# A change to a kernel

A Trainium2 kernel in raw Bass. Each change is traced through the code before it is run; then its result is given, and at the end why.

## The inputs

From the reference program:

~~~python
kernel_name = 'mk_vit_tower_cls_d2_tok_img512_r4_6244b1'
~~~

The reference program's inputs, by name, type and shape:

~~~text
x: float32 [32, 3, 64, 64]
cls_tok: float32 [1, 1, 128]
L0_tok_W: float32 [128, 768]
L0_tok_b: float32 [128]
L0_attn_wq: complex64 [8, 16, 16]
L0_attn_wk: complex64 [8, 16, 16]
L0_attn_wv: complex64 [8, 16, 16]
L0_attn_w1: complex64 [128, 128]
L0_attn_w2: complex64 [128, 128]
L0_attn_gn_scale: float32 [128]
L0_attn_gn_bias: float32 [128]
L0_ffn_gate_w: float32 [8, 128]
L0_ffn_gate_b: float32 [8]
L0_ffn_sw1: float32 [2, 512, 128]
L0_ffn_sb1: float32 [2, 512]
L0_ffn_sw2: float32 [2, 128, 512]
L0_ffn_sb2: float32 [2, 128]
L0_ffn_rw1: float32 [8, 512, 128]
L0_ffn_rb1: float32 [8, 512]
L0_ffn_rw2: float32 [8, 128, 512]
L0_ffn_rb2: float32 [8, 128]
L1_attn_w_qkv: float32 [128, 1536]
L1_attn_b_qkv: float32 [1536]
L1_attn_th1: float32 [8, 8]
L1_attn_th2: float32 [8, 8]
L1_attn_w_out: float32 [512, 128]
L1_attn_b_out: float32 [128]
L1_ffn_Wg: float32 [128, 32]
L1_ffn_W1: float32 [32, 128, 128]
L1_ffn_b1: float32 [32, 128]
L1_ffn_W2: float32 [32, 128, 128]
L1_ffn_b2: float32 [32, 128]
~~~

## The kernel

This version passes the check below. Parts that the changes do not touch are left out, as marked.

~~~python
from contextlib import ExitStack
import numpy as np
import concourse.bass as bass
from concourse import mybir
F32 = mybir.dt.float32
I32 = mybir.dt.int32
U32 = mybir.dt.uint32
F32R = mybir.dt.float32r
BF16 = mybir.dt.bfloat16
ALU = mybir.AluOpType
ACT = mybir.ActivationFunctionType
AX = mybir.AxisListType
B, S, D = 32, 17, 128
T = B * S
IMGS = 7
GT = IMGS * S
G = -(-T // GT)
# ... lines 18 to 24 left out
HALF = T // 2
HC = 4
EM = 32
CAP = int(np.ceil(1.25 * 2 * T / EM))
SLOTS = CAP + CAP % 2
CHUNK = 8
QS = EM // CHUNK
CW = CHUNK * SLOTS
PAIR = 2 * SLOTS
# ... lines 34 to 37 left out
def rows(g):
    return min(GT, T - g * GT)
def cols(g):
    return slice(g * GT, g * GT + rows(g))
def build(nc, dram, out):
    with ExitStack() as ctx:
        def sb(name, shape, dt=F32):
            return ctx.enter_context(nc.sbuf_tensor(name, shape, dt))
        def sb_in(scope, name, shape, dt=F32):
            return scope.enter_context(nc.sbuf_tensor(name, shape, dt))
        def sem(name):
            return ctx.enter_context(nc.semaphore(name))
        ps = ctx.enter_context(nc.psum_tensor("ps", [128, 8, 512], F32))
# ... lines 51 to 53 left out
        iota = sb("iota", [GT, EM])
# ... lines 55 to 69 left out
        router_w = sb("router_w", [128, EM])
        before = sb("before", [GT, GT])
        ones = sb("ones", [GT, GT])
        slot_row = sb("slot_row", [GT, SLOTS])
        slot_col = sb("slot_col", [PAIR, 1])
        pair_sel = sb("pair_sel", [EM, EM // 2, PAIR], BF16)
        own_row = sb("own_row", [2 * CHUNK, CHUNK])
        ones_r = sb("ones_r", [2 * CHUNK, 128], F32R)
        moe_b1 = sb("moe_b1", [128, EM])
        moe_b2 = sb("moe_b2", [EM, D])
        h = sb("h", [GT, G, D])
        xn = sb("xn", [GT, G, D])
        xT = sb("xT", [128, T])
        bn = sb("bn", [GT, G, 6])
        mv = sb("mv", [GT, G, 2])
        ln_var = sb("ln_var", [GT, G])
        ln_tmp = sb("ln_tmp", [GT, G])
# ... lines 87 to 93 stand in the diff
        r_max = sb("r_max", [GT, G])
        r_sum = sb("r_sum", [GT, G])
        weight = sb("weight", [GT, G, EM])
        w_rows = sb("w_rows", [GT, G, WR], F32R)
        w_rowsT = sb("w_rowsT", [WR, T], F32R)
        weightT = sb("weightT", [EM, T])
        fallback = sb("fallback", [GT, G])
        kept = sb("kept", [GT, G])
# ... lines 102 to 110 left out
        slots = sb("slots", [GT, G, EM])
# ... lines 112 to 118 left out
        slotT = sb("slotT", [EM, T], BF16)
        x_hi = sb("x_hi", [GT, G, D], F32R)
        x_lo = sb("x_lo", [GT, G, D], F32R)
        buf = sb("buf", [128, 2, CW + 2 * SLOTS])
        pre = sb("pre", [128, CW])
        wrow = sb("wrow", [2 * CHUNK, 2, CW], F32R)
        back = sb("back", [PAIR, 8, T], F32R)
        yT = sb("yT", [128, T])
        w_hl = sb("w_hl", [GT, G * QS, 2 * CHUNK], F32R)
        with ExitStack() as retention:
            patchesT = sb_in(retention, "patchesT", [128, KC, T])
# ... lines 130 to 136 left out
            kT = sb_in(retention, "kT", [128, 2, T])
            qab = sb_in(retention, "qab", [128, 4, T])
# ... lines 139 to 148 left out
            zT = sb_in(retention, "zT", [128, T])
# ... lines 150 to 170 left out
        disp = sb("disp", [GT, 2, G, CW], F32R)
        mhid = sb("mhid", [128, QS, CHUNK // 2, 3 * SLOTS])
        o_hi = sb("o_hi", [PAIR, QS, 4 * D], F32R)
        o_lo = sb("o_lo", [PAIR, QS, 4 * D], F32R)
# ... lines 175 to 209 left out
        weight_ready = sem("weight_ready")
        w_turned = sem("w_turned")
        wT_ready = sem("wT_ready")
# ... lines 213 to 253 left out
        slots_ready = sem("slots_ready")
        gaps_zero = sem("gaps_zero")
        x_split = sem("x_split")
        w_split = sem("w_split")
        onehot_ready = sem("onehot_ready")
        gather_done = sem("gather_done")
        buf_ready = sem("buf_ready")
        wrow_done = sem("wrow_done")
# ... lines 262 to 267 stand in the diff
        mout_lo = sem("mout_lo")
        spread_done = sem("spread_done")
        back_ready = sem("back_ready")
        combined = sem("combined")
        yT_ready = sem("yT_ready")
        y_turned = sem("y_turned")
        result_ready = sem("result_ready")
        stored = sem("stored")
        blk = ctx.enter_context(nc.Block())
        def here(eng, *names):
            for n in names:
                eng.wait_ge(loaded[n], 16)
        def halves(ap):
            return ap.rearrange("p (a n) -> p a n", a=2)
# ... lines 282 to 312 left out
            sp.wait_ge(stored, 16 * G)
        @blk.gpsimd
        def _(pool):
            def load(name, dst, src):
                pool.dma_start(dst, src).then_inc(loaded[name], 16)
            nc.gpsimd.memset(h[:, G - 1, :], 0.0)
            nc.gpsimd.memset(vg[:, G - 1, :], 0.0)
# ... lines 320 to 326 stand in the diff
            load("embed_rows", embed_rows[:], dram["embed_rows"])
            load("embed_ind", embed_ind[:], dram["embed_ind"])
            load("sign", sign[:], dram["sign"])
            load("gn_scale", gn_scale[:], dram["gn_scale"].partition_broadcast(GT))
            load("gn_bias", gn_bias[:], dram["gn_bias"].partition_broadcast(GT))
            load("gate_w", gate_w[:], dram["gate_w"])
            load("gate_b", gate_b[:], dram["gate_b"].partition_broadcast(GT))
# ... lines 334 to 348 left out
            load("moe_b1", moe_b1[:], dram["moe_b1"])
            load("moe_b2", moe_b2[:], dram["moe_b2"])
            for name, tile in (("slot_row", slot_row), ("slot_col", slot_col), ("pair_sel", pair_sel),
                               ("own_row", own_row)):
                load(name, tile[:], dram[name])
            pool.wait_ge(gexp_ready, 1)
            nc.gpsimd.tensor_scalar(gate[:], gate[:], 1.0, None, ALU.add).then_inc(gexp1_ready, 1)
            pool.wait_ge(grecip_ready, 1)
            nc.gpsimd.tensor_tensor(gate[:], gate[:], vg[:, :, 2 * D:3 * D], ALU.mult).then_inc(pool_step, 1)
            pool.wait_ge(pool_step, 1)
            here(pool, "gn_scale", "gn_bias")
            nc.gpsimd.tensor_tensor(gate_s[:], gate[:], gn_scale[:].unsqueeze(1).to_broadcast([GT, G, D]),
                                    ALU.mult).then_inc(gates_ready, 1)
            nc.gpsimd.tensor_tensor(gate_o[:], gate[:], gn_bias[:].unsqueeze(1).to_broadcast([GT, G, D]),
                                    ALU.mult).then_inc(gates_ready, 1)
            def split_w1(e, slot, w_use, reuse):
# ... lines 365 to 367 left out
                nc.gpsimd.tensor_tensor(w1_hi[slot][:], w1_slot[slot][:], one[:].to_broadcast([128, FF]),
                                        ALU.mult).then_inc(w1_hi_ready, 1)
                pool.wait_ge(w1_hi_ready, e + 1)
                nc.gpsimd.tensor_tensor(w1_lo[slot][:], w1_slot[slot][:], w1_hi[slot][:].bitcast(F32),
                                        ALU.subtract).then_inc(w1_split, 1)
            def split_w2(e, slot, w_use, spent):
                pool.wait_ge(w2_loaded[slot], w_use)
                if spent is not None:
                    pool.wait_ge(down_done, spent)
                nc.gpsimd.tensor_tensor(w2_hi[slot][:], w2_slot[slot][:],
                                        one[:].unsqueeze(2).to_broadcast([128, FC, D]), ALU.mult).then_inc(w2_hi_ready, 1)
                pool.wait_ge(w2_hi_ready, e + 1)
                nc.gpsimd.tensor_tensor(w2_lo[slot][:], w2_slot[slot][:], w2_hi[slot][:].bitcast(F32),
                                        ALU.subtract).then_inc(w2_split, 1)
# ... lines 382 to 385 left out
            here(pool, "own_sel")
# ... lines 387 to 389 left out
            nc.gpsimd.tensor_tensor(mix_w[:].rearrange("p h g m -> p (h g) m"),
                                    th1[:].unsqueeze(2).to_broadcast([GT, H * H, S]),
                                    sel_m[:].unsqueeze(1).to_broadcast([GT, H * H, S]),
                                    ALU.mult).then_inc(mixw_ready, 1)
            nc.gpsimd.tensor_tensor(mix2_w[:].rearrange("p c h m -> p (c h) m"),
                                    th2[:].rearrange("p c h -> p (c h)").unsqueeze(2).to_broadcast([HC * S, 2 * H, S]),
                                    sel_m[0:HC * S].unsqueeze(1).to_broadcast([HC * S, 2 * H, S]),
                                    ALU.mult).then_inc(mixw_ready, 1)
            for p in range(2):
                pool.wait_ge(hid_hi_ready, p + 1)
                nc.gpsimd.tensor_tensor(hid_lo[:, 0, 2 * p:2 * p + 2, :], hid[:, 0, 2 * p:2 * p + 2, :],
                                        hid_hi[:, 0, 2 * p:2 * p + 2, :].bitcast(F32),
                                        ALU.subtract).then_inc(hid_lo0_ready, 1)
# ... lines 403 to 413 left out
            nc.gpsimd.memset(mhid[:], 0.0).then_inc(gaps_zero, 1)
            pool.wait_ge(x_split, 1)
            nc.gpsimd.tensor_tensor(x_lo[:], xn[:], x_hi[:].bitcast(F32), ALU.subtract).then_inc(x_split, 1)
        @blk.scalar
        def _(act):
            def turn_out(layer):
                for g in range(G):
                    act.wait_ge(xn_turned, layer * G + g + 1)
                    nc.scalar.copy(xT[:, cols(g)], ps[:, 5 + g % 2, 0:rows(g)]).then_inc(xT_ready, 1)
            turn_out(0)
            here(act, "sign")
            for u in range(6):
# ... lines 426 to 428 left out
                if kind == 0:
                    nc.scalar.copy(halves(kT[:, j, :]), src).then_inc(proj_out, 1)
# ... lines 431 to 433 left out
                else:
                    nc.scalar.mul(halves(qab[:, 2 * j + 1, :]), src, -1.0).then_inc(proj_out, 1)
            act.wait_ge(zeroed, 1)
            for g in range(G):
                act.wait_ge(vg_done, g + 1)
                nc.scalar.copy(vg[0:rows(g), g, :], ps[0:rows(g), 4 + g % 4, 0:3 * D]).then_inc(vg_out, 1)
# ... lines 440 to 448 left out
            for g in range(G):
                act.wait_ge(z_turned, g + 1)
                nc.scalar.copy(zT[:, cols(g)], ps[:, 5 + g % 2, 0:rows(g)]).then_inc(zT_ready, 1)
            turn_out(1)
            act.wait_ge(shifted, 1)
            nc.scalar.activation(probs[:, :, 0:ER], probs[:, :, 0:ER], ACT.Exp).then_inc(exp_ready, 1)
            def gelus(e, parity, split=None, spent=None):
                for c in range(FC):
                    act.wait_ge(up_done, e * FC + (c + 1))
                    if split is not None and c % 2 == 0:
                        act.wait_ge(split[0], split[1] + c // 2)
                    nc.scalar.activation(halves(hid[:, parity, c]), ps[:, 2 * (c % 2):2 * (c % 2) + 2, 0:HALF],
                                         ACT.Gelu, bias=b1_cols[:, bass.ds(e * FC + c, 1)]).then_inc(hid_ready, 1)
                    if c % 2:
                        act.wait_ge(hid_ready, e * FC + (c + 1))
                        if spent is not None:
                            act.wait_ge(down_done, spent)
                        nc.scalar.copy(hid_hi[:, parity, c - 1:c + 1, :],
                                       hid[:, parity, c - 1:c + 1, :]).then_inc(hid_hi_ready, 1)
            here(act, "b1_cols")
            gelus(0, 0)
            for g in range(G):
                act.wait_ge(w_turned, g + 1)
                nc.scalar.copy(w_rowsT[:, cols(g)], ps[0:WR, 4 + g % 4, 0:rows(g)]).then_inc(wT_ready, 1)
# ... lines 473 to 479 left out
            here(act, "b_qk")
            for u in range(8):
                act.wait_ge(qk_done, u + 1)
                dst = qT[:, u, :] if u < 4 else k1T[:, u - 4, :]
                nc.scalar.activation(halves(dst), ps[:, 2 * (u % 2):2 * (u % 2) + 2, 0:HALF], ACT.Identity,
                                     bias=b_qk[:, u:u + 1]).then_inc(qk_out, 1)
            for i in range(G + 2):
                if 0 <= i - 1 < G:
                    g = i - 1
                    act.wait_ge(p_turned, g + 1)
                    nc.scalar.copy(pT[:, g % 2, :, 0:rows(g)],
                                   ps[0:HC * S, 5, 0:256].rearrange("p (c n) -> p c n", c=2)[:, :, 0:rows(g)]
                                   ).then_inc(pT_ready, 1)
                if 0 <= i - 2 < G:
                    g = i - 2
                    n = rows(g)
                    for p in range(2):
                        act.wait_ge(attn_turned, 2 * g + p + 1)
                        nc.scalar.copy(attnT[0:n, g % 2, p, :, 0:n],
# ... lines 499 to 504 left out
                if 0 <= i - 2 < G:
                    g = i - 2
                    act.wait_ge(pv_done, g + 1)
                    nc.scalar.copy(aoT[:, g % 2, :, 0:rows(g)],
                                   ps[:, 3, 0:4 * GT].rearrange("p (c n) -> p c n", c=4)[:, :, 0:rows(g)]
                                   ).then_inc(ao_ready, 1)
            turn_out(3)
            nc.scalar.copy(x_hi[:], xn[:]).then_inc(x_split, 1)
            act.wait_ge(shifted, 2)
# ... lines 514 to 531 stand in the diff
        def _(dve):
            steps = [0]
            def step(ins):
                steps[0] += 1
                ins.then_inc(dve_step, 1)
                dve.wait_ge(dve_step, steps[0])
            def rsqrt(out_, var, tmp):
                step(nc.vector.tensor_scalar(out_.bitcast(I32), var.bitcast(I32), -0.5, float(RSQRT_SEED),
                                             ALU.mult, ALU.add))
                for _ in range(3):
                    step(nc.vector.tensor_tensor(tmp, out_, out_, ALU.mult))
                    step(nc.vector.scalar_tensor_tensor(tmp, tmp, -0.5, var, ALU.mult, ALU.mult))
                    step(nc.vector.scalar_tensor_tensor(out_, tmp, 1.5, out_, ALU.add, ALU.mult))
            joined = [0]
            def layernorm(join=None, stats=True):
                if join is not None:
# ... lines 548 to 562 left out
                step(nc.vector.tensor_scalar(ln_var[:], mv[:, :, 1], EPS, None, ALU.add))
                rsqrt(ln_rstd[:], ln_var[:], ln_tmp[:])
                for g in range(G):
                    nc.vector.tensor_scalar(xn[:, g, :], h[:, g, :], mv[:, g, 0:1], ln_rstd[:, g:g + 1],
                                            ALU.subtract, ALU.mult).then_inc(xn_ready, 1)
            def top2(n_experts, nth):
                p = probs[:, :, 0:n_experts]
                shape = [GT, G, n_experts]
                step(nc.vector.tensor_reduce(r_max[:], p, AX.X, ALU.max))
                nc.vector.tensor_tensor(p, p, r_max[:].unsqueeze(2).to_broadcast(shape),
                                        ALU.subtract).then_inc(shifted, 1)
                dve.wait_ge(exp_ready, nth)
                step(nc.vector.tensor_reduce(r_sum[:], p, AX.X, ALU.add))
                step(nc.vector.reciprocal(r_sum[:], r_sum[:]))
                step(nc.vector.tensor_tensor(p, p, r_sum[:].unsqueeze(2).to_broadcast(shape), ALU.mult))
                for g in range(G):
                    last = nc.vector.max(top8[:, g, :], probs[:, g, 0:n_experts])
                step(last)
                for g in range(G):
                    last = nc.vector.max_index(top_i[:, g, :], top8[:, g, :], probs[:, g, 0:n_experts])
                step(last)
                step(nc.vector.tensor_copy(top_f[:], top_i[:]))
# ... lines 585 to 594 stand in the diff
                else:
                    step(ins)
            dve.wait_ge(zeroed, 1)
            def embedded(g):
                dve.wait_ge(embed_done, g + 1)
                return nc.vector.tensor_copy(h[0:rows(g), g, :], ps[0:rows(g), g, 0:D])
            layernorm(embedded)
            here(dve, "decay")
            for g in range(G):
# ... lines 604 to 606 left out
                for r in range(4):
# ... lines 608 to 610 left out
                    nc.vector.tensor_tensor(sd[0:n, g % 2, r, :, :, 0:n], src,
                                            decay[0:n, r, :, 0:n].unsqueeze(2).to_broadcast([n, 2, 2, n]),
                                            ALU.mult).then_inc(s_out, 1)
# ... lines 614 to 620 left out
            step(nc.vector.tensor_reduce(gn_sum[:], y_h, AX.X, ALU.add))
            step(nc.vector.tensor_scalar(gn_sum[:], gn_sum[:], 1.0 / E16, None, ALU.mult))
            step(nc.vector.tensor_tensor(yc_h, y_h, gn_sum[:].unsqueeze(2).to_broadcast(per_head), ALU.subtract))
            step(nc.vector.tensor_tensor(y[:], yc[:], yc[:], ALU.mult))
            step(nc.vector.tensor_reduce(gn_sum[:], y_h, AX.X, ALU.add))
            step(nc.vector.tensor_scalar(gn_sum[:], gn_sum[:], 1.0 / E16, EPS, ALU.mult, ALU.add))
            rsqrt(gn_rstd[:], gn_sum[:], gn_tmp[:])
            step(nc.vector.tensor_tensor(yc_h, yc_h, gn_rstd[:].unsqueeze(2).to_broadcast(per_head), ALU.mult))
            dve.wait_ge(gates_ready, 2)
            step(nc.vector.tensor_tensor(yc[:], yc[:], gate_s[:], ALU.mult))
            nc.vector.tensor_tensor(yc[:], yc[:], gate_o[:], ALU.add).then_inc(z_ready, 1)
            def retained(g):
                n = rows(g)
                dve.wait_ge(ret_done, g + 1)
                return nc.vector.tensor_tensor(h[0:n, g, :], ps[0:n, g, 0:D], h[0:n, g, :], ALU.add)
            layernorm(retained)
            for g in range(G):
                dve.wait_ge(xT_ready, G + g + 1)
                step(nc.vector.tensor_copy(xT_hi[:, cols(g)], xT[:, cols(g)]))
                nc.vector.tensor_tensor(xT_lo[:, cols(g)], xT[:, cols(g)], xT_hi[:, cols(g)].bitcast(F32),
                                        ALU.subtract).then_inc(xT_split, 1)
            n = rows(G - 1)
            here(dve, "gate_b", "iota")
            dve.wait_ge(logits_done, 1)
            nc.vector.tensor_tensor(probs[:, 0:G - 1, 0:ER],
                                    ps[0:GT, 7, 0:(G - 1) * ER].rearrange("p (g e) -> p g e", e=ER),
                                    gate_b[:].unsqueeze(1).to_broadcast([GT, G - 1, ER]), ALU.add)
            step(nc.vector.tensor_tensor(probs[0:n, G - 1, 0:ER], ps[0:n, 7, (G - 1) * ER:G * ER],
                                         gate_b[0:n, :], ALU.add))
            top2(ER, 1)
            step(nc.vector.tensor_tensor(weight[:, :, 0:ER], picked[:, :, 0:ER], probs[:, :, 0:ER], ALU.mult))
            step(nc.vector.tensor_copy(w_rows[:, :, 0:ER], weight[:, :, 0:ER]))
            nc.vector.tensor_tensor(w_rows[:, :, ER:2 * ER], weight[:, :, 0:ER],
                                    w_rows[:, :, 0:ER].bitcast(F32), ALU.subtract).then_inc(weight_ready, 1)
            def low(e, parity, p):
                dve.wait_ge(hid_hi_ready, e * 2 + (p + 1))
                nc.vector.tensor_tensor(hid_lo[:, parity, 2 * p:2 * p + 2, :], hid[:, parity, 2 * p:2 * p + 2, :],
                                        hid_hi[:, parity, 2 * p:2 * p + 2, :].bitcast(F32),
                                        ALU.subtract).then_inc(hid_lo_ready, 1)
            def spread_weights(first, last_):
                for x in range(first, last_):
                    dve.wait_ge(w_all_done, x + 1)
                    nc.vector.tensor_copy(halves(w_all[:, x, :]), ps[:, 6:8, 0:HALF]).then_inc(w_all_out, 1)
            def combine0(e, parity):
                for a in range(2):
                    half = slice(a * HALF, (a + 1) * HALF)
                    dve.wait_ge(down_done, e * 2 + (3 + a))
                    nc.vector.tensor_tensor(scaled[:, half], ps[:, 6 - 2 * parity + a, 0:HALF],
                                            w_all[:, bass.ds(e - NS, 1), half].rearrange("p a n -> p (a n)"),
                                            ALU.mult).then_inc(scaled_ready, 1)
                    dve.wait_ge(scaled_ready, e * 2 + (a - 3))
                    nc.vector.tensor_tensor(acc[:, half], acc[:, half], scaled[:, half],
                                            ALU.add).then_inc(down_used, 1)
# ... lines 674 to 682 left out
            for a in range(2):
                dve.wait_ge(down_done, 5 + a)
                nc.vector.tensor_copy(acc[:, a * HALF:(a + 1) * HALF],
                                      ps[:, 4 + a, 0:HALF]).then_inc(down_used, 1)
# ... lines 687 to 708 left out
            def values_out(g):
                n = rows(g)
                dve.wait_ge(v_done, g + 1)
                nc.vector.tensor_tensor(v1[0:n, g, :], ps[0:n, V_BANKS[g % 4], :], b_v[0:n, :],
                                        ALU.add).then_inc(v_out, 1)
            def mask_dots(g):
# ... lines 715 to 717 left out
                for p in range(2):
                    dve.wait_ge(dots_done, 2 * g + p + 1)
                    src = ps[0:n, p, 0:4 * GT].rearrange("p (c n) -> p c n", c=4)[:, :, 0:n]
                    nc.vector.tensor_tensor(dots_m[0:n, g % 2, p, :, 0:n], src,
                                            block_scaled[0:n, 0:n].unsqueeze(1).to_broadcast([n, 4, n]),
                                            ALU.mult).then_inc(dots_out, 1)
# ... lines 724 to 728 left out
            for i in range(G + 3):
                if i < G:
# ... lines 731 to 733 left out
                    step(nc.vector.tensor_reduce(sm_max[0:n, i % 2], mixed, AX.X, ALU.max))
                    nc.vector.tensor_tensor(sm_e[0:n, i % 2], mixed,
                                            sm_max[0:n, i % 2].unsqueeze(2).to_broadcast([n, H, S]),
                                            ALU.subtract).then_inc(mix_read, 1)
                if i < G:
                    dve.wait_ge(sme_ready, i + 1)
                    step(nc.vector.tensor_reduce(sm_sum[0:n, i % 2], sm_e[0:n, i % 2], AX.X, ALU.add))
                    step(nc.vector.reciprocal(sm_sum[0:n, i % 2], sm_sum[0:n, i % 2]))
                    nc.vector.tensor_tensor(sm_p[0:n, i % 2], sm_e[0:n, i % 2],
                                            sm_sum[0:n, i % 2].unsqueeze(2).to_broadcast([n, H, S]),
                                            ALU.mult).then_inc(smp_ready, 1)
# ... lines 745 to 747 left out
                if i >= 3:
# ... lines 749 to 751 left out
                    nc.vector.tensor_tensor(h[0:m, g, :], ps[0:m, 6, 0:D], h[0:m, g, :],
                                            ALU.add).then_inc(hadd, 1)
                if 2 <= i + 1 < G:
                    mask_dots(i + 1)
                if 0 <= i - 1 < G:
# ... lines 757 to 761 left out
                    for p in range(2):
                        src = ps[0:m, 5, 0:H * S].rearrange("p (h m) -> p h m", h=H)[:, 4 * p:4 * p + 4]
                        nc.vector.tensor_tensor(
                            attn[0:m, g % 2, 4 * p:4 * p + 4, 0:m].rearrange("p h (b m) -> p h b m", m=S),
                            src.unsqueeze(2).to_broadcast([m, 4, m // S, S]),
                            block[0:m, 0:m].rearrange("p (b m) -> p b m", m=S).unsqueeze(1).to_broadcast(
                                [m, 4, m // S, S]), ALU.mult).then_inc(attn_ready, 1)
# ... lines 769 to 772 left out
            nc.vector.tensor_copy(probs[:, 0:G - 1, :],
                                  ps[0:GT, 7, 0:(G - 1) * EM].rearrange("p (g e) -> p g e", e=EM))
            step(nc.vector.tensor_copy(probs[0:n, G - 1, :], ps[0:n, 7, (G - 1) * EM:G * EM]))
            top2(EM, 2)
            step(nc.vector.tensor_tensor(r_sum[:], top8[:, :, 0], top8[:, :, 1], ALU.add))
            step(nc.vector.tensor_scalar(r_sum[:], r_sum[:], 1e-9, None, ALU.max))
            step(nc.vector.reciprocal(r_sum[:], r_sum[:]))
            step(nc.vector.tensor_tensor(probs[:], probs[:], r_sum[:].unsqueeze(2).to_broadcast([GT, G, EM]),
                                         ALU.mult))
            dve.wait_ge(rank_done, 1)
            spans = [(GT, slice(0, G - 1), (G - 1) * EM), (n, slice(G - 1, G), EM)]
# ... lines 784 to 875 stand in the diff
                nc.vector.scalar_tensor_tensor(ymoe[0:n, g, :], ps[0:n, g, 0:D], kept[0:n, g:g + 1],
                                               h[0:n, g, :], ALU.mult, ALU.add).then_inc(result_ready, 1)
        @blk.tensor
        def _(pe):
            def mm(out_, lhsT, rhs, first=True, last=True):
                return nc.tensor.matmul(out_, lhsT, rhs, start=first, stop=last)
            def turn(ready, base, src, turned, evacuated, after=False, bank=5, banks=2):
                for g in range(G):
                    n = rows(g)
                    pe.wait_ge(ready, base[g])
                    if g >= banks or after:
                        pe.wait_ge(evacuated[0], evacuated[1] + max(g + 1 - banks, 0))
                    nc.tensor.transpose(ps[0:src.shape[2], bank + g % banks, 0:n], src[0:n, g, :],
                                        ident[0:n, 0:n]).then_inc(turned, 1)
            def turn_tokens(layer):
                turn(xn_ready, [layer * G + g + 1 for g in range(G)], xn, xn_turned, (xT_ready, layer * G))
            here(pe, "patch_w")
            for c in range(KC - 1):
                pe.wait_ge(patches_loaded[c], 16)
                for g in range(G):
                    mm(ps[0:rows(g), g, 0:D], patchesT[:, c, cols(g)], patch_w[:, c, :], c == 0, False)
            here(pe, "embed_ind", "embed_rows")
            pe.wait_ge(patches_loaded[KC - 1], 16)
            for g in range(G):
                n = rows(g)
                mm(ps[0:n, g, 0:D], patchesT[:, KC - 1, cols(g)], patch_w[:, KC - 1, :], False, False)
                mm(ps[0:n, g, 0:D], embed_ind[:, 0:n], embed_rows[:], False, True).then_inc(embed_done, 1)
            here(pe, "ident")
            turn_tokens(0)
            here(pe, "w_proj", "w_vg")
            pe.wait_ge(xT_ready, G)
            for u in range(6):
                if u >= 2:
                    pe.wait_ge(proj_out, u - 1)
                for a in range(2):
                    last = mm(ps[:, 2 * (u % 2) + a, 0:HALF], w_proj[:, u, :], xT[:, a * HALF:(a + 1) * HALF])
                last.then_inc(proj_done, 1)
            for g in range(G):
                if g >= 4:
                    pe.wait_ge(vg_out, g - 3)
                mm(ps[0:rows(g), 4 + g % 4, 0:3 * D], xT[:, cols(g)], w_vg[:]).then_inc(vg_done, 1)
            def scores(g):
                n = rows(g)
                for r in range(4):
# ... lines 920 to 923 left out
                    for j in range(2):
                        last = mm(dst[:, j, :, 0:n], kT[32 * r:32 * r + 32, j, cols(g)],
                                  qab[32 * r:32 * r + 32, 2 * j:2 * j + 2, cols(g)])
# ... lines 927 to 947 left out
            for g in range(G):
                n = rows(g)
                pe.wait_ge(zT_ready, g + 1)
                mm(ps[0:n, g, 0:D], zT[:, cols(g)], w_ret_out[:]).then_inc(ret_done, 1)
# ... lines 952 to 999 left out
            pe.wait_ge(wT_ready, G)
# ... lines 1001 to 1016 left out
            for g in range(G):
                pe.wait_ge(down_used, 2 * (EA - 1) - (1 if (g + 1) * GT <= HALF else 0))
# ... lines 1019 to 1030 left out
            def values(g):
                if g >= len(V_BANKS):
                    pe.wait_ge(v_out, g - len(V_BANKS) + 1)
                mm(ps[0:rows(g), V_BANKS[g % 4], :], xT[:, cols(g)], w_qkv[:, 2 * H * DH:]).then_inc(v_done, 1)
# ... lines 1035 to 1084 left out
            def attend(g):
# ... lines 1086 to 1089 left out
                for hh in range(H):
                    last = mm(ps[64 * (hh % 2):64 * (hh % 2) + 64, 3, (hh // 2) * GT:(hh // 2) * GT + n],
                              v1[0:n, g, hh * DH:(hh + 1) * DH], attnT[0:n, g % 2, hh // 4, hh % 4, 0:n])
                last.then_inc(pv_done, 1)
            def project(g):
# ... lines 1095 to 1098 left out
                for c in range(4):
                    last = mm(ps[0:n, 6, 0:D], aoT[:, g % 2, c, 0:n], w_out[:, c, :], c == 0, c == 3)
# ... lines 1101 to 1125 left out
            here(pe, "router_w", "before", "ones", "moe_b2")
            pe.wait_ge(xT_ready, 4 * G)
            for g in range(G):
                last = mm(ps[0:rows(g), 7, g * EM:(g + 1) * EM], xT[:, cols(g)], router_w[:])
            last.then_inc(logits_done, 1)
            pe.wait_ge(picked_ready, 1)
            for g in range(G):
                n = rows(g)
                for f in range(g):
# ... lines 1135 to 1225 stand in the diff
def lay_out(i):
    f = np.float32
    a = {}
    x = i["x"].reshape(B, 3, 4, 16, 4, 16).transpose(1, 3, 5, 0, 2, 4).reshape(3 * 256, B, 16)
    xp = np.zeros((3 * 256, B, S), f)
    xp[:, :, 1:] = x
    a["patchesT"] = xp.reshape(KC, 128, T).transpose(1, 0, 2)
    a["patch_w"] = i["L0_tok_W"].T.reshape(KC, 128, D).transpose(1, 0, 2)
# ... lines 1234 to 1256 left out
    at = np.arange(GT)
    same = at[:, None] // S == at[None, :] // S
    late = at[None, :] - at[:, None]
    dec = [np.where(same & (late >= 0), g.astype(np.float64) ** np.maximum(late, 0), 0.0) for g in gammas]
    a["decay"] = np.stack(dec).astype(f).reshape(2, 4, GT, GT).transpose(2, 1, 0, 3)
    a["gate_w"] = i["L0_ffn_gate_w"].T
    a["gate_b"] = i["L0_ffn_gate_b"]
    a["iota"] = np.broadcast_to(np.arange(EM, dtype=f), (GT, EM))
# ... lines 1265 to 1268 left out
    a["b1_cols"] = np.concatenate([i["L0_ffn_sb1"], i["L0_ffn_rb1"]]).reshape(EA * FC, 128).T
# ... lines 1270 to 1272 left out
    a["b_qk"] = i["L1_attn_b_qkv"][:2 * H * DH].reshape(8, 128).T
    a["b_v"] = i["L1_attn_b_qkv"][2 * H * DH:]
    a["th1"] = i["L1_attn_th1"].T.reshape(H * H)
    a["th2"] = np.repeat(i["L1_attn_th2"].T.reshape(2, HC, H), S, axis=1).transpose(1, 0, 2)
    a["sel_m"] = (at[:, None] % S == np.arange(S)).astype(f)
# ... lines 1278 to 1282 left out
    a["before"] = (at[:, None] < at[None, :]).astype(f)
    a["ones"] = np.ones((GT, GT), f)
    c = np.arange(SLOTS, dtype=f) - FAR
    a["slot_row"] = np.broadcast_to(c, (GT, SLOTS))
    a["slot_col"] = np.tile(c, 2)[:, None]
    a["pair_sel"] = (np.arange(EM)[:, None, None] == 2 * np.arange(EM // 2)[:, None] +
                     np.arange(PAIR) // SLOTS).astype(f)
    a["own_row"] = np.tile(np.eye(CHUNK, dtype=f), (2, 1))
# ... lines 1291 to 1306 left out
~~~

## The check

Each version is built for the chip and then run in the instruction-level simulator with its race detector on. The run must end, and the outputs must be finite and agree with the reference within bounds. A version can fail by a data race, a semaphore race, a deadlock, NaN or inf, wrong values, a read of memory that it has not written, or a refusal by the build. The simulator fills memory that was never written with NaN and refuses most reads of bytes that still belong to an earlier tile.

## Change 1, to the kernel above

~~~diff
--- before.py
+++ after.py
@@ -87,7 +87,7 @@
         ln_rstd = sb("ln_rstd", [GT, G])
         probs = sb("probs", [GT, G, EM])
         picked = sb("picked", [GT, G, EM])
-        onehot = sb("onehot", [GT, G, EM])
+        second = sb("second", [GT, G, EM])
         top8 = sb("top8", [GT, G, 8])
         top_i = sb("top_i", [GT, G, 8], U32)
         top_f = sb("top_f", [GT, G, 8])
@@ -262,6 +262,7 @@
         wrow_ready = sem("wrow_ready")
         wcast_done = sem("wcast_done")
         mup_done = sem("mup_done")
+        relu_ready = sem("relu_ready")
         mhid_ready = sem("mhid_ready")
         mdown_done = sem("mdown_done")
         mout_hi = sem("mout_hi")
@@ -320,7 +321,7 @@
             nc.gpsimd.memset(y[:, G - 1, :], 0.0)
             nc.gpsimd.memset(probs[:], 0.0)
             nc.gpsimd.memset(slots[:], 0.0)
-            nc.gpsimd.memset(onehot[:], 0.0)
+            nc.gpsimd.memset(second[:], 0.0)
             nc.gpsimd.memset(ones_r[:].bitcast(F32), 1.0)
             nc.gpsimd.memset(one[:], 1.0)
             nc.gpsimd.memset(w_rows[:].bitcast(F32), 1.0).then_inc(zeroed, 1)
@@ -514,18 +515,29 @@
             nc.scalar.activation(probs[:], probs[:], ACT.Exp).then_inc(exp_ready, 1)
             for g in range(G):
                 act.wait_ge(w_turned, G + g + 1)
-                nc.scalar.copy(slotT[:, cols(g)], ps[0:EM, 5 + g % 2, 0:rows(g)]).then_inc(wT_ready, 1)
+                nc.scalar.copy(slotT[:, cols(g)], ps[0:EM, 3 + g % 4, 0:rows(g)]).then_inc(wT_ready, 1)
+            def gathered(q):
+                act.wait_ge(gather_done, q + 1)
+                nc.scalar.copy(buf[:, q % 2, 0:CW], ps[:, 0, 0:CW]).then_inc(buf_ready, 1)
+            gathered(0)
             for g in range(G):
                 act.wait_ge(w_turned, 2 * G + g + 1)
-                nc.scalar.copy(weightT[0:EM, cols(g)], ps[0:EM, 5 + g % 2, 0:rows(g)]).then_inc(wT_ready, 1)
-            for i in range(QS + 2):
-                if i < QS:
-                    act.wait_ge(gather_done, i + 1)
-                    nc.scalar.copy(buf[:, i % 2, 0:CW], ps[:, 0, 0:CW]).then_inc(buf_ready, 1)
-                if i >= 2:
-                    q = i - 2
-                    act.wait_ge(mdown_done, q + 1)
-                    nc.scalar.copy(o_hi[:, q], ps[0:PAIR, 3, :]).then_inc(mout_hi, 1)
+                nc.scalar.copy(weightT[0:EM, cols(g)], ps[0:EM, 3 + g % 4, 0:rows(g)]).then_inc(wT_ready, 1)
+            here(act, "moe_b1")
+            for q in range(QS):
+                act.wait_ge(mup_done, q + 1)
+                if q >= 1:
+                    act.wait_ge(mhid_ready, q)
+                for half in range(2):
+                    for e in range(half, CHUNK, 2):
+                        last = nc.scalar.activation(pre[:, e * SLOTS:(e + 1) * SLOTS],
+                                                    ps[:, 1, e * SLOTS:(e + 1) * SLOTS], ACT.Relu,
+                                                    bias=moe_b1[:, q * CHUNK + e:q * CHUNK + e + 1])
+                    last.then_inc(relu_ready, 1)
+                if q + 1 < QS:
+                    gathered(q + 1)
+                act.wait_ge(mdown_done, q + 1)
+                nc.scalar.copy(o_hi[:, q], ps[0:PAIR, 3, :]).then_inc(mout_hi, 1)
             act.wait_ge(combined, QS)
             nc.scalar.copy(halves(yT[:]), ps[:, 6:8, 0:HALF]).then_inc(yT_ready, 1)
         @blk.vector
@@ -585,10 +597,10 @@
                 numbers = iota[:, 0:n_experts].unsqueeze(1).to_broadcast(shape)
                 nc.vector.tensor_tensor(picked[:, :, 0:n_experts], numbers,
                                         top_f[:, :, 0:1].to_broadcast(shape), ALU.is_equal)
-                step(nc.vector.tensor_tensor(onehot[:, :, 0:n_experts], numbers,
+                step(nc.vector.tensor_tensor(second[:, :, 0:n_experts], numbers,
                                              top_f[:, :, 1:2].to_broadcast(shape), ALU.is_equal))
                 ins = nc.vector.tensor_tensor(picked[:, :, 0:n_experts], picked[:, :, 0:n_experts],
-                                              onehot[:, :, 0:n_experts], ALU.add)
+                                              second[:, :, 0:n_experts], ALU.add)
                 if nth == 2:
                     ins.then_inc(picked_ready, 1)
                     dve.wait_ge(picked_ready, 1)
@@ -784,92 +796,98 @@
             for rws, gs, width in spans:
                 at = gs.start * EM
                 last = nc.vector.scalar_tensor_tensor(
-                    onehot[0:rws, gs].rearrange("p g e -> p (g e)"), ps[0:rws, 5, at:at + width], float(CAP),
+                    second[0:rws, gs].rearrange("p g e -> p (g e)"), ps[0:rws, 5, at:at + width], float(CAP),
                     picked[0:rws, gs].rearrange("p g e -> p (g e)"), ALU.is_lt, ALU.mult)
             step(last)
             for rws, gs, width in spans:
                 at = gs.start * EM
                 last = nc.vector.scalar_tensor_tensor(
                     slots[0:rws, gs].rearrange("p g e -> p (g e)"), ps[0:rws, 5, at:at + width], float(FAR),
-                    onehot[0:rws, gs].rearrange("p g e -> p (g e)"), ALU.subtract, ALU.mult)
+                    second[0:rws, gs].rearrange("p g e -> p (g e)"), ALU.subtract, ALU.mult)
             last.then_inc(slots_ready, 1)
-            nc.vector.tensor_tensor(weight[:], onehot[:], probs[:], ALU.mult).then_inc(weight_ready, 1)
-            here(dve, "slot_row", "slot_col", "own_row", "moe_b1")
-            def onehots(q, groups=range(G)):
-                if not 0 <= q < QS:
+            nc.vector.tensor_tensor(weight[:], second[:], probs[:], ALU.mult).then_inc(weight_ready, 1)
+            here(dve, "slot_row", "slot_col", "own_row")
+            def onehots(q, g):
+                if q >= QS:
                     return
-                if q >= 2 and 0 in groups:
+                m = rows(g)
+                if q >= 2:
                     dve.wait_ge(wrow_done, q - 1)
-                for g in groups:
-                    m = rows(g)
-                    last_ = nc.vector.tensor_tensor(
-                        disp[0:m, q % 2, g].rearrange("p (e c) -> p e c", e=CHUNK),
-                        slots[0:m, g, q * CHUNK:(q + 1) * CHUNK].unsqueeze(2).to_broadcast([m, CHUNK, SLOTS]),
-                        slot_row[0:m].unsqueeze(1).to_broadcast([m, CHUNK, SLOTS]), ALU.is_equal)
-                if G - 1 in groups:
-                    last_.then_inc(onehot_ready, 1)
+                nc.vector.tensor_tensor(
+                    disp[0:m, q % 2, g].rearrange("p (e c) -> p e c", e=CHUNK),
+                    slots[0:m, g, q * CHUNK:(q + 1) * CHUNK].unsqueeze(2).to_broadcast([m, CHUNK, SLOTS]),
+                    slot_row[0:m].unsqueeze(1).to_broadcast([m, CHUNK, SLOTS]),
+                    ALU.is_equal).then_inc(onehot_ready, 1)
             dve.wait_ge(slots_ready, 1)
-            onehots(0)
+            for g in range(G):
+                onehots(0, g)
             dve.wait_ge(weight_ready, 2)
             w_q = weight[:].rearrange("p g (q e) -> p (g q) e", q=QS)
             step(nc.vector.tensor_copy(w_hl[:, :, 0:CHUNK], w_q))
             nc.vector.tensor_tensor(w_hl[:, :, CHUNK:2 * CHUNK], w_q, w_hl[:, :, 0:CHUNK].bitcast(F32),
                                     ALU.subtract).then_inc(w_split, 1)
-            step(nc.vector.tensor_reduce(r_max[:], weight[:], AX.X, ALU.add))
-            nc.vector.tensor_scalar(fallback[:], r_max[:], 1e-12, None, ALU.is_le)
-            step(nc.vector.tensor_scalar(kept[:], r_max[:], 1e-12, None, ALU.is_gt))
-            for g in range(G):
-                last = nc.vector.scalar_tensor_tensor(h[:, g, :], xn[:, g, :], fallback[:, g:g + 1],
-                                                      h[:, g, :], ALU.mult, ALU.add)
-            step(last)
-            def backs(q, part):
-                if 0 <= q < QS:
-                    for u in (8 * q + 2 * part, 8 * q + 2 * part + 1):
-                        dve.wait_ge(spread_done, u + 1)
-                        if q >= 2:
-                            dve.wait_ge(combined, q - 1)
-                        nc.vector.tensor_scalar(halves(back[:, (u // 2) % 8, :])[:, u % 2],
-                                                ps[0:PAIR, 4 + u % 2, 0:HALF],
-                                                slot_col[:, 0:1], None, ALU.is_equal).then_inc(back_ready, 1)
+            def slot_weights(q):
+                dve.wait_ge(wrow_done, q + 1)
+                if q >= 2:
+                    dve.wait_ge(wcast_done, q - 1)
+                nc.vector.tensor_tensor(
+                    wrow[:, q % 2].rearrange("p (e c) -> p e c", e=CHUNK),
+                    ps[0:2 * CHUNK, 2, 0:CW].rearrange("p (e c) -> p e c", e=CHUNK),
+                    own_row[:].unsqueeze(2).to_broadcast([2 * CHUNK, CHUNK, SLOTS]),
+                    ALU.mult).then_inc(wrow_ready, 1)
+            def backs(q, units):
+                for u in range(8 * q + units[0], 8 * q + units[1]):
+                    dve.wait_ge(spread_done, u + 1)
+                    if q >= 2:
+                        dve.wait_ge(combined, q - 1)
+                    nc.vector.tensor_scalar(halves(back[:, (u // 2) % 8, :])[:, u % 2],
+                                            ps[0:PAIR, 4 + u % 2, 0:HALF],
+                                            slot_col[:, 0:1], None, ALU.is_equal).then_inc(back_ready, 1)
+            def low_out(q):
+                dve.wait_ge(mout_hi, q + 1)
+                nc.vector.tensor_tensor(o_lo[:, q], ps[0:PAIR, 3, :], o_hi[:, q].bitcast(F32),
+                                        ALU.subtract).then_inc(mout_lo, 1)
             dve.wait_ge(gaps_zero, 1)
-            for i in range(QS + 2):
-                if i == 0:
-                    onehots(1)
-                backs(i - 1, 0)
-                onehots(i + 1 if i else QS, range(0, 2))
-                backs(i - 1, 1)
-                if 0 <= i - 1 < QS:
-                    q = i - 1
-                    dve.wait_ge(mup_done, q + 1)
-                    step(nc.vector.tensor_tensor(
-                        pre[:].rearrange("p (e c) -> p e c", e=CHUNK),
-                        ps[:, 1, 0:CW].rearrange("p (e c) -> p e c", e=CHUNK),
-                        moe_b1[:, q * CHUNK:(q + 1) * CHUNK].unsqueeze(2).to_broadcast([128, CHUNK, SLOTS]),
-                        ALU.add))
-                    step(nc.vector.tensor_scalar(pre[:], pre[:], 0.0, None, ALU.max))
-                    dve.wait_ge(wcast_done, q + 1)
-                    for half in range(2):
-                        last = nc.vector.tensor_tensor(
-                            mhid[:, q, :, 2 * half * SLOTS:(2 * half + 1) * SLOTS],
-                            ps[:, 0, 0:CW].rearrange("p (e c) -> p e c", e=CHUNK)[:, half::2],
-                            pre[:].rearrange("p (e c) -> p e c", e=CHUNK)[:, half::2], ALU.mult)
-                    last.then_inc(mhid_ready, 1)
-                backs(i - 1, 2)
-                onehots(i + 1 if i else QS, range(2, 4))
-                if i < QS:
-                    dve.wait_ge(wrow_done, i + 1)
-                    nc.vector.tensor_tensor(
-                        wrow[:, i % 2].rearrange("p (e c) -> p e c", e=CHUNK),
-                        ps[0:2 * CHUNK, 2, 0:CW].rearrange("p (e c) -> p e c", e=CHUNK),
-                        own_row[:].unsqueeze(2).to_broadcast([2 * CHUNK, CHUNK, SLOTS]),
-                        ALU.mult).then_inc(wrow_ready, 1)
-                backs(i - 1, 3)
-                onehots(i + 1 if i else QS, range(4, 5))
-                if i >= 2:
-                    q = i - 2
-                    dve.wait_ge(mout_hi, q + 1)
-                    nc.vector.tensor_tensor(o_lo[:, q], ps[0:PAIR, 3, :], o_hi[:, q].bitcast(F32),
-                                            ALU.subtract).then_inc(mout_lo, 1)
+            onehots(1, 0)
+            onehots(1, 1)
+            slot_weights(0)
+            for g in range(2, G):
+                onehots(1, g)
+            for q in range(QS):
+                backs(q, (0, 1))
+                if q >= 1:
+                    low_out(q - 1)
+                backs(q, (1, 2))
+                onehots(q + 2, 0)
+                backs(q, (2, 3))
+                onehots(q + 2, 1)
+                backs(q, (3, 4))
+                dve.wait_ge(wcast_done, q + 1)
+                for half in range(2):
+                    dve.wait_ge(relu_ready, 2 * q + half + 1)
+                    last = nc.vector.tensor_tensor(
+                        mhid[:, q, :, 2 * half * SLOTS:(2 * half + 1) * SLOTS],
+                        ps[:, 2, 0:CW].rearrange("p (e c) -> p e c", e=CHUNK)[:, half::2],
+                        pre[:].rearrange("p (e c) -> p e c", e=CHUNK)[:, half::2], ALU.mult)
+                last.then_inc(mhid_ready, 1)
+                backs(q, (4, 5))
+                onehots(q + 2, 2)
+                backs(q, (5, 6))
+                onehots(q + 2, 3)
+                backs(q, (6, 7))
+                if q + 1 < QS:
+                    slot_weights(q + 1)
+                backs(q, (7, 8))
+                onehots(q + 2, 4)
+                if q == 0:
+                    step(nc.vector.tensor_reduce(r_max[:], weight[:], AX.X, ALU.add))
+                    nc.vector.tensor_scalar(fallback[:], r_max[:], 1e-12, None, ALU.is_le)
+                    step(nc.vector.tensor_scalar(kept[:], r_max[:], 1e-12, None, ALU.is_gt))
+                    for g in range(G):
+                        last = nc.vector.scalar_tensor_tensor(h[:, g, :], xn[:, g, :], fallback[:, g:g + 1],
+                                                              h[:, g, :], ALU.mult, ALU.add)
+                    step(last)
+            low_out(QS - 1)
             for g in range(G):
                 n = rows(g)
                 dve.wait_ge(y_turned, g + 1)
@@ -1135,91 +1153,110 @@
                     mm(ps[0:n, 5, g * EM:(g + 1) * EM], ones[:, 0:n], picked[:, f, :], f == 0, False)
                 last = mm(ps[0:n, 5, g * EM:(g + 1) * EM], before[0:n, 0:n], picked[0:n, g, :], g == 0, True)
             last.then_inc(rank_done, 1)
-            turn(slots_ready, [1] * G, slots, w_turned, (wT_ready, G))
-            turn(weight_ready, [2] * G, weight, w_turned, (wT_ready, 2 * G), True)
+            turn(slots_ready, [1] * G, slots, w_turned, (wT_ready, G), bank=3, banks=4)
             here(pe, "m1", "m2", "pair_sel")
-            pe.wait_ge(w_split, 1)
             pe.wait_ge(x_split, 2)
-            def gather(q):
-                pe.wait_ge(onehot_ready, q + 1)
-                if q >= 1:
-                    pe.wait_ge(buf_ready, q)
-                if q >= 2:
-                    pe.wait_ge(mhid_ready, q - 1)
+            def gather(q, part):
+                if part == 0:
+                    if q >= 1:
+                        pe.wait_ge(buf_ready, q)
+                x = (x_hi, x_lo)[part]
                 for g in range(G):
                     n = rows(g)
-                    for part in (x_hi, x_lo):
-                        last = mm(ps[:, 0, 0:CW], part[0:n, g, :], disp[0:n, q % 2, g, :],
-                                  g == 0 and part is x_hi, g == G - 1 and part is x_lo)
-                last.then_inc(gather_done, 1)
+                    if part == 0:
+                        pe.wait_ge(onehot_ready, q * G + g + 1)
+                    last = mm(ps[:, 0, 0:CW], x[0:n, g, :], disp[0:n, q % 2, g, :],
+                              g == 0 and part == 0, g == G - 1 and part == 1)
+                if part == 1:
+                    last.then_inc(gather_done, 1)
             def weight_rows(q):
                 if q >= 1:
-                    pe.wait_ge(wrow_ready, q)
+                    pe.wait_ge(mhid_ready, q)
                 for g in range(G):
                     n = rows(g)
                     last = mm(ps[0:2 * CHUNK, 2, 0:CW], w_hl[0:n, g * QS + q, :], disp[0:n, q % 2, g, :],
                               g == 0, g == G - 1)
                 last.then_inc(wrow_done, 1)
-            def moe_up(q):
-                pe.wait_ge(buf_ready, q + 1)
-                if q >= 1:
-                    pe.wait_ge(mhid_ready, q)
-                for e in range(CHUNK):
+            def moe_up(q, part):
+                if part == 0:
+                    pe.wait_ge(buf_ready, q + 1)
+                    pe.wait_ge(gaps_zero, 1)
+                    if q >= 1:
+                        pe.wait_ge(relu_ready, 2 * q)
+                for e in range(4 * part, 4 * part + 4):
                     last = mm(ps[:, 1, e * SLOTS:(e + 3) * SLOTS], m1[:, q * CHUNK + e, :],
                               buf[:, q % 2, e * SLOTS:(e + 3) * SLOTS])
-                last.then_inc(mup_done, 1)
+                if part == 1:
+                    last.then_inc(mup_done, 1)
             def weight_cast(q):
                 pe.wait_ge(wrow_ready, q + 1)
-                pe.wait_ge(buf_ready, min(q + 2, QS))
-                mm(ps[:, 0, 0:CW], ones_r[:], wrow[:, q % 2, :]).then_inc(wcast_done, 1)
-            def moe_down(q):
-                pe.wait_ge(mhid_ready, q + 1)
-                if q >= 1:
-                    pe.wait_ge(mout_lo, q)
-                for p in range(CHUNK // 2):
+                mm(ps[:, 2, 0:CW], ones_r[:], wrow[:, q % 2, :]).then_inc(wcast_done, 1)
+            def moe_down(q, part):
+                if part == 0:
+                    pe.wait_ge(mhid_ready, q + 1)
+                    if q >= 1:
+                        pe.wait_ge(mout_lo, q)
+                for p in (2 * part, 2 * part + 1):
                     for half in range(2):
                         last = mm(ps[0:PAIR, 3, p * D:(p + 1) * D],
                                   mhid[:, q, p, half * SLOTS:half * SLOTS + PAIR],
                                   m2[:, q * CHUNK + 2 * p + half, :], half == 0, half == 1)
-                last.then_inc(mdown_done, 1)
+                if part == 1:
+                    last.then_inc(mdown_done, 1)
             def spread(u):
                 if u >= 2:
                     pe.wait_ge(back_ready, u - 1)
                 mm(ps[0:PAIR, 4 + u % 2, 0:HALF], pair_sel[:, u // 2, :],
                    slotT[:, (u % 2) * HALF:(u % 2 + 1) * HALF]).then_inc(spread_done, 1)
-            def combine(q):
-                pe.wait_ge(mout_lo, q + 1)
-                pe.wait_ge(back_ready, 8 * q + 8)
-                for p in range(4):
-                    for part in (o_hi, o_lo):
+            def combine(q, part):
+                if part == 0:
+                    pe.wait_ge(mout_lo, q + 1)
+                    pe.wait_ge(back_ready, 8 * q + 8)
+                for p in (2 * part, 2 * part + 1):
+                    for o in (o_hi, o_lo):
                         for a in range(2):
-                            last = mm(ps[:, 6 + a, 0:HALF], part[:, q, p * D:(p + 1) * D],
+                            last = mm(ps[:, 6 + a, 0:HALF], o[:, q, p * D:(p + 1) * D],
                                       back[:, (4 * q + p) % 8, a * HALF:(a + 1) * HALF], False,
-                                      q == QS - 1 and p == 3 and part is o_lo)
-                last.then_inc(combined, 1)
-            pe.wait_ge(wT_ready, 3 * G)
-            for a in range(2):
-                mm(ps[:, 6 + a, 0:HALF], moe_b2[:], weightT[0:EM, a * HALF:(a + 1) * HALF], True, False)
-            def spreads(q, part):
-                if 0 <= q < QS:
-                    spread(8 * q + 2 * part)
-                    spread(8 * q + 2 * part + 1)
-            for i in range(QS + 3):
-                if i < QS:
-                    gather(i)
-                spreads(i - 1, 0)
-                if i >= 3:
-                    combine(i - 3)
-                spreads(i - 1, 1)
-                if 0 <= i - 1 < QS:
-                    moe_up(i - 1)
-                    weight_cast(i - 1)
-                spreads(i - 1, 2)
-                if i < QS:
-                    weight_rows(i)
-                spreads(i - 1, 3)
-                if 0 <= i - 2 < QS:
-                    moe_down(i - 2)
+                                      q == QS - 1 and p == 3 and o is o_lo)
+                if part == 1:
+                    last.then_inc(combined, 1)
+            gather(0, 0)
+            gather(0, 1)
+            pe.wait_ge(w_split, 1)
+            weight_rows(0)
+            turn(weight_ready, [2] * G, weight, w_turned, (wT_ready, 2 * G), bank=3, banks=4)
+            for q in range(QS):
+                moe_up(q, 0)
+                if q == 0:
+                    pe.wait_ge(wT_ready, 3 * G)
+                spread(8 * q)
+                moe_up(q, 1)
+                weight_cast(q)
+                spread(8 * q + 1)
+                if q + 1 < QS:
+                    gather(q + 1, 0)
+                spread(8 * q + 2)
+                if q + 1 < QS:
+                    gather(q + 1, 1)
+                spread(8 * q + 3)
+                if q >= 1:
+                    combine(q - 1, 0)
+                else:
+                    mm(ps[:, 6, 0:HALF], moe_b2[:], weightT[0:EM, 0:HALF], True, False)
+                spread(8 * q + 4)
+                if q >= 1:
+                    combine(q - 1, 1)
+                else:
+                    mm(ps[:, 7, 0:HALF], moe_b2[:], weightT[0:EM, HALF:T], True, False)
+                spread(8 * q + 5)
+                if q + 1 < QS:
+                    weight_rows(q + 1)
+                spread(8 * q + 6)
+                moe_down(q, 0)
+                spread(8 * q + 7)
+                moe_down(q, 1)
+            combine(QS - 1, 0)
+            combine(QS - 1, 1)
             pe.wait_ge(yT_ready, 1)
             for g in range(G):
                 nc.tensor.transpose(ps[0:rows(g), g, 0:D], yT[:, cols(g)], ident[:]).then_inc(y_turned, 1)
~~~

### Trace

1. The diff, hunk by hunk.
 - `onehot` is renamed `second` (declaration, memset, `top2`, CAP test, slots, weight).
 - New semaphore `relu_ready`.
 - ACT: slotT and weightT copies move from banks 5/6 to `3 + g % 4`; `gathered(0)` sits between them; ACT now does the Relu into `pre` from bank 1, the `buf` copies and `o_hi`.
 - DVE: `onehots(q, g)` increments once per group; `slot_weights` and `low_out` are split out, and `backs` now takes a range of units; mhid reads bank 2 instead of 0; the fallback work moves to the end of q = 0.
 - PE: both `turn` calls use bank=3, banks=4, and the weight one loses `True`; gather, moe_up, moe_down and combine are halved; weight_cast moves to bank 2; the main loop is reordered.

2. Constants. T = 544, GT = 119, G = 5, rows(4) = 68, HALF = 272, CAP = 43, SLOTS = 44, CW = 352, PAIR = 88, QS = 4.

3. The rename. `second` is zeroed by Pool before `zeroed`, written in `top2`, then rewritten by the CAP test. No printed line still uses `onehot`. Size is unchanged, so this closes.

4. Slot turns. PE waits `slots_ready` 1, which DVE raises after its last read of rank bank 5. Groups 0..4 go to banks 3, 4, 5, 6, 3. Group 4 meets `g >= banks` and waits `wT_ready` for 5 + 1 = 6, meaning ACT has copied group 0 out of bank 3. The copies use `3 + g % 4`, the same banks. After this turn PE knows only `wT_ready` >= 6.

5. Main loop, is there a cycle? At q = 0, moe_up(0,0) needs `buf_ready` 1, from `gathered(0)`, which needs only `gather_done` 1. `wT_ready` 15 comes from the ACT weight copies that follow. weight_cast(0) needs `wrow_ready` 1; DVE reaches slot_weights(0) after onehots(1,0) and (1,1). gather(1) needs `buf_ready` 1 and `onehot_ready` 6 to 10, all issued before backs(0). spread(4) needs `back_ready` 3, with onehots(2,0) in front of it gated by `wrow_done` 1, already given. weight_rows(1) needs `mhid_ready` 1, which needs `wcast_done` 1 and `relu_ready` 2; both precede it. backs unit 6 needs `spread_done` 7, and spread(6) needs `back_ready` 5, reached. ACT then waits `mdown_done` 1 after `gathered(1)`, whose `gather_done` 2 is earlier on PE.
 At q = 1, spread(8) needs `back_ready` 7, combine(0) needs `mout_lo` 1, and low_out(0) follows unit 8. Each is satisfied. At q = 3 the gather and rows of q = 4 are skipped, and `low_out(3)` feeds the last combine. No cycle.

6. Banks 0, 1 and 2 in the loop. Bank 0: gather(q) waits `buf_ready` q, so ACT's copy of q-1 is finished. Bank 1: moe_up(q) waits `relu_ready` 2q, both halves of the previous read. Bank 2: weight_cast(q) waits `wrow_ready` q+1, after the DVE read of the rows; weight_rows(q) waits `mhid_ready` q, after the DVE read of the cast. `pre`: ACT waits `mhid_ready` q before overwriting it. All ordered.

7. `disp` and `buf`. onehots(2, g) overwrites disp[0] after `wrow_done` 1; gather(0) is earlier in PE order, and the Trainium skill's TensorE page says matmuls complete in program order. buf[0] is rewritten by gathered(2) after `gather_done` 3. On PE gather(2) follows moe_up(0) and moe_up(1), so it is safe. moe_up with e = 7 reads columns 308 to 440, which is the buffer's width; the added `gaps_zero` wait orders Pool's memset of `buf[:, :, CW:]`.

8. Banks 4 to 7 in the loop. The first spread into bank 4 follows `pe.wait_ge(wT_ready, 3 * G)`. The moe_b2 matmuls into banks 6 and 7 follow that wait too. spread(u) waits `back_ready` u-1, so the bank's last reader is done. moe_down(q) into bank 3 waits `mout_lo` q. These close.

9. The weight turn. Its call is `turn(weight_ready, [2] * G, weight, w_turned, (wT_ready, 2 * G), bank=3, banks=4)`. The guard is `if g >= banks or after:`. `after` is now False, so g = 0, 1, 2, 3 take no wait on `wT_ready`; only g = 4 waits, for 10 + 1 = 11. The old call passed True and waited 10 at g = 0.
 Group 0 writes bank 3, which last held slot group 4; ACT reads it as `slotT[:, cols(4)]` and then raises `wT_ready` to 10. Groups 1, 2, 3 write banks 4, 5, 6, which ACT reads at counts 7, 8, 9. PE has observed only 6.

10. Does another chain order ACT's copies before those transposes? PE's waits in between are:
 - the loads m1, m2, pair_sel; no printed line ties them to the slot copies, and pair_sel is issued by Pool long before;
 - `x_split` 2, from ACT's `x_hi` copy, which is before the slot copies in ACT's program, and from Pool;
 - `onehot_ready` 1 to 5, from DVE, which waited on `slots_ready`, its own work and loads;
 - `w_split` 1, from DVE after `weight_ready` 2;
 - `weight_ready` 2, from DVE.
 gather(0) skips `buf_ready` because q = 0, and weight_rows(0) skips `mhid_ready`. The first ACT result that would carry the slot copies along is `buf_ready` 1, awaited in moe_up(0,0), after the turn. Nothing orders the two.

11. What that does. Ten gather matmuls and five row matmuls sit between, so ACT has probably finished in time and the values may well be right. Elapsed time is not an ordering, however. The PE write to banks 3 to 6 and the ACT read of the same partitions (0 to 31) and columns are unordered; the skill's PSUM page says TensorE writing while ScalarE reads one bank and quadrant is a collision, to be guarded by semaphore.

12. Remaining places. The fallback block reads `weight` and rewrites `h` and `r_max` only on DVE with steps, before the result. `xn` is only read there. combine(0) waits `back_ready` 8, and backs for q = 2 waits `combined` 1 before reusing the four back rows. Nothing further appears.

13. Forecast. Everything in the reordered loop closes; the one open place is the weight turn, whose first four transposes lost the wait for `wT_ready` 10 while ACT's slotT copies still read those banks. That unordered pair exists on every schedule, so the race detector should report it ahead of any value comparison.

Verdict before the run: it fails with a data race (chance of passing: 7 in 100).

### Result

The version failed with a data race.

~~~text
PsumBankConflict: PSUM bank conflict (core 0): PE WRITE(ps) and the earlier Activation READ(ps) both use PSUM bank 3, partitions 0-31, and nothing orders them: the earlier instruction is Activation instruction #183 and engine PE is only synchronized with Activation instructions through #179.
Prior Instruction I-653 : ACT TensorCopy wait:S[w_turned]>=10 out=[dt.bfloat16@slotT_set+476:[[544, 32], [1, 68]]] in=[dt.float32@ps_set+1536:[[4096, 32], [1, 68]]]  update:S[wT_ready]++1
Current Instruction I-2675 :  PE Matmult wait:S[weight_ready]>=2 out=[dt.float32@ps_set+1536:[[4096, 32], [1, 119]]] in=[dt.float32@ident_set:[[128, 119], [1, 119]], dt.float32@weight_set:[[160, 119], [1, 32]]] start_tensor_calc=True stop_tensor_calc=True is_transpose=True tile_size=(128, 32) tile_position=(0, 0)  update:S[w_turned]++1
~~~

## Trying a fix

Step 9 found this fault. The message's PE write, a transpose waiting `weight_ready` 2, hits bank 3, partitions 0-31, where the ACT copy waiting `w_turned` 10 reads 68 columns: `slotT` group 4. Restoring `True` beside the new banks supplies the missing wait for `wT_ready` 10.

~~~diff
--- before.py
+++ after.py
@@ -1225,5 +1225,5 @@
             pe.wait_ge(w_split, 1)
             weight_rows(0)
-            turn(weight_ready, [2] * G, weight, w_turned, (wT_ready, 2 * G), bank=3, banks=4)
+            turn(weight_ready, [2] * G, weight, w_turned, (wT_ready, 2 * G), True, bank=3, banks=4)
             for q in range(QS):
                 moe_up(q, 0)
~~~

Groups 0 to 3 now wait for `wT_ready` 10, which follows all five `slotT` copies, and group 4 still waits for 11. The wait cannot close a cycle: those copies need only `w_turned` 10, from slot transposes issued earlier on PE, and precede `gathered(0)`. The remaining risk is a second fault in the reordered loop, hidden until now; its printed waits for banks 0 to 7, `disp`, `buf` and `pre` hold on recount. Chance of passing: 88 in 100.

The patched version passed the check.

The pass confirms that waiting for all the slot copies closes the conflict, and no second fault showed; the patched version was not run on a chip. The patch cures the fault: group 0 itself needs the full count, so PE's program order makes the later groups wait anyway. It gives up only the overlap of the first weight transposes with the slot copies still running.

## Why change 1 failed

The deciding rule, on the Trainium skill's PSUM page, is that accesses by two engines to one bank and quadrant must be ordered. Before the change the positional `True` of the weight turn gave that order on banks 5 and 6. A run on a chip could go wrong: overlap raises `PSUM_COLLISION` and corrupts reads, but with fifteen matmuls between the two turns an actual overlap is not certain (not run).

The trace in hindsight. The forecast before the change was right. Steps 9 and 10 decided it. One sentence of step 10 is false: the first ACT result that PE awaits and that carries all the slot copies is not `buf_ready` 1 in moe_up(0,0), but `wT_ready` 11, awaited at group 4 of the weight turn, as step 9 says. That wait still comes after the transposes of groups 0 to 3, so the conclusion stands. The patched version's pass agrees with steps 5 to 8 and 12 about cycles and about reuse of banks, `disp`, `buf` and `back`, in the simulator only. Banks 4, 5 and 6 are named in step 9 but not in the message; they follow from the same guard.

To carry over. When a rotation over PSUM banks is moved or widened and reused by a second pass, check that the second pass's first writes are ordered, by a wait or a chain of waits, after the first pass's last readers of the same banks, and that a positional flag such as `after` survives the edit of the call.
